# Paired selective-scan (Mamba) blocks, then a normalised gated feed-forward layer

A Trainium2 kernel in raw Bass, and a series of changes to it. Each change is traced through the code, then its result is given.

The kernel walks the sequence in chunks of 256 rows, in steps from -1 to `CH`, and splits each step into two halves, one for each of the two scan blocks. From step 0 to step `CH - 1`, each half scans one block over 16 states while the convolution, projections and softplus of the next half, and the norm and feed-forward work of an earlier chunk, are interleaved into the same 16 iterations. The scalar engine makes `dA` and the activations, gpsimd makes the B products, the vector engine runs the scans, and the tensor engine sums the states into `y` and does all projections. State tiles go round a ring of five `states` slots, `dA` round three PSUM banks, and all tensor-engine outputs except `y` round three `misc` banks with one filled and one freed count each. Work on different engines is ordered by explicit semaphore counts, most of them computed from chunk, half and state index.

## The inputs

The reference program's inputs, by name, type and shape:

~~~text
L0_attn_x: float32 [1, 8192, 512]
L0_attn_in_w1: float32 [1024, 256]
L0_attn_conv_w1: float32 [512, 4]
L0_attn_conv_b1: float32 [512]
L0_attn_xproj_w1: float32 [64, 512]
L0_attn_dt_w1: float32 [512, 32]
L0_attn_dt_b1: float32 [512]
L0_attn_A_log1: float32 [512, 16]
L0_attn_D1: float32 [512]
L0_attn_out_w1: float32 [256, 512]
L0_attn_in_w2: float32 [1024, 256]
L0_attn_conv_w2: float32 [512, 4]
L0_attn_conv_b2: float32 [512]
L0_attn_xproj_w2: float32 [64, 512]
L0_attn_dt_w2: float32 [512, 32]
L0_attn_dt_b2: float32 [512]
L0_attn_A_log2: float32 [512, 16]
L0_attn_D2: float32 [512]
L0_attn_out_w2: float32 [256, 512]
L0_ffn_w_gate: int32 [1536, 512]
L0_ffn_w_up: int32 [1536, 512]
L0_ffn_w_down: int32 [512, 1536]
~~~

## The kernel

This version passes the check below.

~~~python
from contextlib import ExitStack
import concourse.bass as bass
from concourse import mybir
ALU = mybir.AluOpType
ACT = mybir.ActivationFunctionType
F32 = mybir.dt.float32
I32 = mybir.dt.int32
P = 128
T = 256
TB = T // P
NS = 16
NQ = 2
TAPS = 4
EPS = 1e-5
WEIGHT_SCALE = 1.0 / 127.0
LOG1P_LEAD = 0.005232691452828611
LOG1P_FACTORS = [(-2.3216866366639644, 0.43240686292846314), (-1.4247358216099517, 2.702103630824708),
                 (1.009357722539173, 1.1060623827831724), (-0.08225184120489804, 3.257468775834742)]
NF = len(LOG1P_FACTORS)
MISC = 3
JOBS = {
    0: [("O", "fin"), ("Z0", "scan"), ("Z1", "scan"), ("P", "front"), ("T0", "ffn"), ("T1", "ffn"),
        ("D0", "front"), ("D1", "front"), ("G0", "ffn"), ("G1", "ffn"), ("G2", "ffn"), ("G3", "ffn"),
        ("X0", "ahead"), ("G4", "ffn"), ("X1", "ahead"), ("G5", "ffn")],
    1: [("G6", "ffn"), ("G7", "ffn"), ("G8", "ffn"), ("G9", "ffn"), ("O", "fin"), ("Z0", "scan"), ("Z1", "scan"),
        ("P", "front"), ("G10", "ffn"), ("G11", "ffn"), ("D0", "front"), ("D1", "front"), ("W0", "ffn"),
        ("W1", "ffn"), ("X0", "ahead"), ("X1", "ahead")],
}
BANK = {(h, name): (i + h * len(JOBS[0])) % MISC for h in (0, 1) for i, (name, _) in enumerate(JOBS[h])}
def ring(n, slots):
    short = next(k for k in range(slots) if (n - k * (slots - 1)) % slots == 0)
    full = n - short * (slots - 1)
    return [i % slots if i < full else (i - full) % (slots - 1) for i in range(n)]
def uses_back(slots, at):
    return next(n for n in range(1, len(slots)) if slots[at - n] == slots[at])
SLOTS = 5
SLOT = ring(NQ * NS, SLOTS)
PAIR_BANKS = 3
PAIR_BANK = ring(2 * NQ * NS, PAIR_BANKS)
def parts_of(c, h, chunks):
    if c < 0:
        return {"front", "ahead"} if h == 1 else {"ahead"}
    if c >= chunks:
        return {0: {"fin", "ffn"}, 1: {"ffn"}}[h]
    parts = {"scan"}
    if c > 0 or h == 1:
        parts.add("fin")
    if c > 0:
        parts.add("ffn")
    if c < chunks - 1 or h == 0:
        parts.add("front")
    if c < chunks - 1:
        parts.add("ahead")
    return parts
def jobs_of(c, h, chunks):
    return [(name, BANK[h, name]) for name, part in JOBS[h] if part in parts_of(c, h, chunks)]
def used_before(c, bank, chunks):
    known = c if isinstance(c, int) else 2
    n = sum(b == bank for k in range(-1, known) for h in (0, 1) for _, b in jobs_of(k, h, chunks))
    if isinstance(c, int):
        return n
    per_step = sum(b == bank for h in (0, 1) for _, b in jobs_of(2, h, chunks))
    return (c - 2) * per_step + n
class MiscJob:
    def __init__(self, c, h, name, chunks):
        sort_c = c if isinstance(c, int) else 2
        listed = [(k, n, b) for k in (0, 1) for n, b in jobs_of(sort_c, k, chunks)]
        at = [(k, n) for k, n, _ in listed].index((h, name))
        self.bank = listed[at][2]
        self.before = used_before(c, self.bank, chunks) + sum(b == self.bank for _, _, b in listed[:at])
def mamba_pair_ffn_kernel(nc, xT, x, in_wT, conv_w, conv_b, xproj_wT, dt_wT, dt_b, A_log, Dp, out_wT,
                          w_gateT, w_upT, w_downT, ident_in, out):
    L, DIM = x.shape
    DM = DIM // NQ
    KM = DM // P
    DI = in_wT[0].shape[1] // 2
    DT = DI // P
    R = dt_wT[0].shape[0]
    KD = DIM // P
    HID = w_gateT.shape[1]
    FT = HID // P
    CH = L // T
    NG = 4
    assert L % T == 0 and CH >= 5 and DT == 4 and KM == 2 and TB == 2 and FT == 12 and KD == 4
    bc_scratch = nc.dram_tensor("bc_scratch", [NQ, 2 * NS, T], F32).ap()
    with ExitStack() as ctx:
        def sb(name, shape, dt=F32):
            return ctx.enter_context(nc.sbuf_tensor(name, shape, dt))
        def sem(name):
            return ctx.enter_context(nc.semaphore(name))
        in_w = sb("in_w", [P, NQ, KM, 2 * DI])
        xproj_w = sb("xproj_w", [P, NQ, DT, R + 2 * NS])
        dt_w = sb("dt_w", [R, NQ, DI])
        out_w = sb("out_w", [P, NQ, DT, DM])
        gate_w = sb("gate_w", [P, KD, HID])
        up_w = sb("up_w", [P, KD, HID])
        down_w = sb("down_w", [P, FT, DIM])
        ident = sb("ident", [P, P])
        conv_ws = sb("conv_ws", [P, NQ, DT, TAPS])
        conv_bs = sb("conv_bs", [P, NQ, DT])
        dt_bs = sb("dt_bs", [P, NQ, DT])
        a_neg = sb("a_neg", [P, NQ, DT, NS])
        d_skip = sb("d_skip", [P, NQ, DT])
        b_rows = sb("b_rows", [P, NG, T])
        c_rows = sb("c_rows", [P, NG, T])
        states = sb("states", [P, SLOTS, DT, T])
        carry = sb("carry", [P, NQ, NS, DT])
        delta = sb("delta", [P, NQ, DT, T])
        du = sb("du", [P, NQ, DT, T])
        xc = sb("xc", [P, NQ, DT, T])
        x_in = sb("x_in", [P, NQ, KM, T])
        xh = sb("xh", [P, DT, TAPS - 1 + T])
        halo = sb("halo", [P, NQ, DT, TAPS - 1])
        tmp4 = sb("tmp4", [P, 4, T])
        th_x = sb("th_x", [P, 2, T])
        sq_2 = sb("sq_2", [P, 2, T])
        dt_sb = sb("dt_sb", [R + 2 * NS, T])
        zs = sb("zs", [P, DT, T])
        res = sb("res", [P, TB, DIM])
        xn = sb("xn", [P, TB, DIM])
        xnT = sb("xnT", [P, KD, T])
        th_g = sb("th_g", [P, 2, T])
        up_f = sb("up_f", [P, 2, T])
        hid = sb("hid", [P, FT, T])
        stats = sb("stats", [P, 2, TB, 6])
        mv = sb("mv", [P, 2, TB, 2])
        rstd = sb("rstd", [P, 2, TB])
        negm = sb("negm", [P, 2, TB])
        shift = sb("shift", [P, 2, TB])
        var_eps = sb("var_eps", [P, 2, TB])
        minus_half = sb("minus_half", [P, TB])
        minus_one = sb("minus_one", [P, TB])
        sq_bias = sb("sq_bias", [P, NF])
        eps_c = sb("eps_c", [P, TB])
        pacer = sb("pacer", [P, 1])
        dA = ctx.enter_context(nc.psum_tensor("dA", [P, PAIR_BANKS, 2, T], F32))
        y = ctx.enter_context(nc.psum_tensor("y", [P, DT, T], F32))
        misc = ctx.enter_context(nc.psum_tensor("misc", [P, MISC, 2, T], F32))
        s_w_small = sem("small_weights_loaded")
        s_w_ffn = sem("ffn_weights_loaded")
        s_prep = sem("small_weights_scaled")
        s_a = sem("A_exponentiated")
        s_ffn_prep = sem("ffn_weights_scaled")
        s_zero = sem("carry_and_halo_zeroed")
        s_x = [sem(f"x_loaded_{q}") for q in range(NQ)]
        s_res = sem("residual_loaded")
        s_bc_saved = sem("B_and_C_saved")
        s_b_row = [sem(f"B_row_loaded_{g}") for g in range(NG)]
        s_c_row = [sem(f"C_row_loaded_{g}") for g in range(NG)]
        s_stored = sem("output_stored")
        s_filled = [sem(f"misc_bank_filled_{b}") for b in range(MISC)]
        s_freed = [sem(f"misc_bank_freed_{b}") for b in range(MISC)]
        s_dA = sem("dA_ready")
        s_dbu = sem("dbu_ready")
        s_scan = sem("scan_done")
        s_prod = sem("C_times_h_done")
        s_sum = sem("y_summed")
        s_skip = sem("y_with_skip_ready")
        s_carry = sem("carry_saved")
        s_xh = sem("xh_ready")
        s_halo = sem("halo_saved")
        s_taps = sem("taps_ready")
        s_pairs = sem("tap_pairs_added")
        s_conv = sem("conv_added")
        s_xth = sem("xc_tanh_ready")
        s_xc = sem("xc_ready")
        s_exp = sem("softplus_exp_ready")
        s_sq = sem("log1p_squares_ready")
        s_fac = sem("log1p_factors_applied")
        s_delta = sem("delta_ready")
        s_du = sem("du_ready")
        s_zth = sem("z_tanh_ready")
        s_gated = sem("y_gated")
        s_stats = sem("norm_stats")
        s_mv = sem("norm_mean_var")
        s_rstd = sem("norm_rstd_steps")
        s_norm = sem("norm_applied")
        s_gth = sem("gate_tanh_ready")
        s_hid = sem("hidden_ready")
        block = ctx.enter_context(nc.Block())
        def filled(eng, job):
            eng.wait_ge(s_filled[job.bank], job.before + 1)
        def freed(eng, job):
            eng.wait_ge(s_freed[job.bank], job.before + 1)
        def bank_free_for(eng, job):
            if not (isinstance(job.before, int) and job.before == 0):
                eng.wait_ge(s_freed[job.bank], job.before)
        def over_chunks(eng, step):
            step(-1)
            step(0)
            step(1)
            with eng.Fori(2, CH - 1) as c:
                step(c)
            step(CH - 1)
            step(CH)
        def slot_of(q, s):
            return SLOT[q * NS + s]
        def pair_bank(q, s, j2):
            return PAIR_BANK[2 * (q * NS + s) + j2]
        def squares_at(k):
            return (th_x[:, :, :], sq_2[:, :, :], xh[:, 0:2, 0:T], xh[:, 2:4, 0:T])[k]
        def early(c, n):
            return isinstance(c, int) and c < n
        @block.sync
        def _(sp):
            small = [
                (in_w, in_wT, "(k p) e -> p k e"), (xproj_w, xproj_wT, "(k p) e -> p k e"),
                (out_w, out_wT, "(k p) e -> p k e"), (conv_ws, conv_w, "(k p) e -> p k e"),
                (a_neg, A_log, "(k p) e -> p k e"),
            ]
            for q in range(NQ):
                sp.dma_start(x_in[:, q, :, :], xT[q, :, 0:T].rearrange("(k p) t -> p k t", p=P)).then_inc(s_x[q], 16)
                for dst, src, how in small:
                    sp.dma_start(dst[:, q, :, :], src[q].rearrange(how, p=P)).then_inc(s_w_small, 16)
                sp.dma_start(dt_w[:, q, :], dt_wT[q]).then_inc(s_w_small, 16)
                for dst, src in ((conv_bs, conv_b), (dt_bs, dt_b), (d_skip, Dp)):
                    sp.dma_start(dst[:, q, :], src[q]).then_inc(s_w_small, 16)
            sp.dma_start(ident[:, :], ident_in).then_inc(s_w_small, 16)
            sp.dma_start(res[:, :, :], x[0:T, :].rearrange("(b p) f -> p b f", p=P)).then_inc(s_res, 16)
            sp.dma_start(gate_w[:, :, :].bitcast(I32), w_gateT.rearrange("(k p) e -> p k e", p=P)).then_inc(s_w_ffn, 16)
            sp.dma_start(up_w[:, :, :].bitcast(I32), w_upT.rearrange("(k p) e -> p k e", p=P)).then_inc(s_w_ffn, 16)
            sp.dma_start(down_w[:, :, :].bitcast(I32), w_downT.rearrange("(k p) e -> p k e", p=P)).then_inc(s_w_ffn, 16)
            def save_b_c(c, q):
                u = 2 * c + q
                freed(sp, MiscJob(c - 1 + q, 1 - q, "P", CH))
                if not early(c, 1):
                    sp.wait_ge(s_dbu, (u - 2) * NS + NS)
                    sp.wait_ge(s_prod, (u - 2) * NS + NS)
                sp.dma_start(bc_scratch[q], dt_sb[R:, :]).then_inc(s_bc_saved, 16)
                sp.wait_ge(s_bc_saved, (u + 1) * 16)
            def load_row(c, q, s, rows, loaded, used, kind):
                if s >= NG or not (early(c, 1) and q == 0):
                    sp.wait_ge(used, (2 * c + q) * NS + s - NG + 1)
                sp.dma_start(rows[:, s % NG, :], bc_scratch[q, kind * NS + s, :].partition_broadcast(P)
                             ).then_inc(loaded[s % NG], 16)
            def load_b(c, q, s):
                load_row(c, q, s, b_rows, s_b_row, s_dbu, 0)
            def load_c(c, q, s):
                load_row(c, q, s, c_rows, s_c_row, s_prod, 1)
            def half(c, q):
                parts = parts_of(2 if not isinstance(c, int) else c, q, CH)
                u = 2 * c + q
                if "scan" in parts:
                    for s in (4, 5):
                        load_b(c, q, s)
                        load_c(c, q, s - 2)
                if q == 0 and not early(c, 2):
                    sp.wait_ge(s_norm, (2 * (c - 2) + 2) * TB)
                    sp.dma_start(out[bass.ds((c - 2) * T, T), :].rearrange("(b p) f -> p b f", p=P),
                                 xn[:, :, :]).then_inc(s_stored, 16)
                if "scan" in parts:
                    for s in (6, 7, 8):
                        load_b(c, q, s)
                        load_c(c, q, s - 2)
                    if not (isinstance(c, int) and c == CH - 1):
                        filled(sp, MiscJob(c, q, "Z1", CH))
                        sp.dma_start(x_in[:, q, :, :],
                                     xT[q, :, bass.ds((c + 1) * T, T)].rearrange("(k p) t -> p k t", p=P)
                                     ).then_inc(s_x[q], 16)
                    for s in (9, 10, 11):
                        load_b(c, q, s)
                        load_c(c, q, s - 2)
                    if q == 0 and not early(c, 1):
                        sp.wait_ge(s_norm, (2 * (c - 1) + 1) * TB)
                        sp.dma_start(res[:, :, :],
                                     x[bass.ds(c * T, T), :].rearrange("(b p) f -> p b f", p=P)).then_inc(s_res, 16)
                    for s in (12, 13, 14, 15):
                        load_b(c, q, s)
                        load_c(c, q, s - 2)
                    load_c(c, q, 14)
                    load_c(c, q, 15)
                if "front" in parts:
                    nxt = (c, 1) if q == 0 else (c + 1, 0)
                    save_b_c(*nxt)
                    for s in range(NG):
                        load_b(*nxt, s)
                        if s >= 2:
                            load_c(*nxt, s - 2)
            def step(c):
                for q in (0, 1):
                    half(c, q)
            over_chunks(sp, step)
            sp.wait_ge(s_norm, 2 * CH * TB)
            sp.dma_start(out[(CH - 1) * T:, :].rearrange("(b p) f -> p b f", p=P), xn[:, :, :]).then_inc(s_stored, 16)
            sp.wait_ge(s_stored, 16 * CH)
        @block.tensor
        def _(pe):
            pe.wait_ge(s_prep, 1)
            pe.wait_ge(s_w_small, 16 * (2 * 9 + 1))
            def mm(out_, lhsT, rhs, k, n):
                return nc.tensor.matmul(out_, lhsT, rhs, start=(k == 0), stop=(k == n - 1), skip_group_check=True)
            def sum_y(c, q, s):
                u = 2 * c + q
                pe.wait_ge(s_prod, u * NS + s + 1)
                if s == 0 and not (early(c, 1) and q == 0):
                    pe.wait_ge(s_skip, u)
                for j2 in range(2):
                    last = mm(y[:, 2 * j2:2 * j2 + 2, :], ident[:, :],
                              states[:, slot_of(q, s), 2 * j2:2 * j2 + 2, :], s, NS)
                last.then_inc(s_sum, 1)
            def half(c, hh):
                kc = 2 if not isinstance(c, int) else c
                parts = parts_of(kc, hh, CH)
                u = 2 * c + hh
                qf, qn = 1 - hh, 1 - hh
                un = u + 1
                def job(name):
                    j = MiscJob(c, hh, name, CH)
                    bank_free_for(pe, j)
                    return j
                def project_in(j2, name, q, first, cc):
                    j = job(f"{name}{j2}")
                    pe.wait_ge(s_x[q], 16 * (cc + 1))
                    for i in range(2):
                        e = first + (2 * j2 + i) * P
                        for k in range(KM):
                            last = mm(misc[:, j.bank, i, :], in_w[:, q, k, e:e + P], x_in[:, q, k, :], k, KM)
                    last.then_inc(s_filled[j.bank], 1)
                def project_out():
                    j = job("O")
                    pe.wait_ge(s_gated, u)
                    for b in range(TB):
                        for k in range(DT):
                            last = mm(misc[:, j.bank, b, :], zs[:, k, b * P:(b + 1) * P], out_w[:, qf, k, :], k, DT)
                    last.then_inc(s_filled[j.bank], 1)
                def xproj():
                    j = job("P")
                    pe.wait_ge(s_xc, 2 * un + 2)
                    for k in range(DT):
                        last = mm(misc[0:R + 2 * NS, j.bank, 0, :], xproj_w[:, qn, k, :], xc[:, qn, k, :], k, DT)
                    last.then_inc(s_filled[j.bank], 1)
                def dt_proj(j2):
                    j = job(f"D{j2}")
                    freed(pe, MiscJob(c, hh, "P", CH))
                    for i in range(2):
                        e = (2 * j2 + i) * P
                        last = mm(misc[:, j.bank, i, :], dt_w[:, qn, e:e + P], dt_sb[0:R, :], 0, 1)
                    last.then_inc(s_filled[j.bank], 1)
                def turn_norm(j2):
                    j = job(f"T{j2}")
                    pe.wait_ge(s_norm, (2 * (c - 1) + 1) * TB)
                    for i in range(2):
                        for b in range(TB):
                            k = 2 * j2 + i
                            last = nc.tensor.transpose(misc[:, j.bank, i, b * P:(b + 1) * P],
                                                       xn[:, b, k * P:(k + 1) * P], ident[:, :])
                    last.then_inc(s_filled[j.bank], 1)
                def gate_up(f):
                    j = job(f"G{f}")
                    if f == 0:
                        freed(pe, MiscJob(c, 0, "T1", CH))
                        pe.wait_ge(s_ffn_prep, 3)
                    for i, w in enumerate((gate_w, up_w)):
                        for k in range(KD):
                            last = mm(misc[:, j.bank, i, :], w[:, k, f * P:(f + 1) * P], xnT[:, k, :], k, KD)
                    last.then_inc(s_filled[j.bank], 1)
                def down(b, third):
                    j = MiscJob(c, hh, f"W{b}", CH)
                    if third == 0:
                        bank_free_for(pe, j)
                    for f in range(4 * third, 4 * third + 4):
                        if b == 0:
                            pe.wait_ge(s_hid, FT * (c - 1) + f + 1)
                        last = mm(misc[:, j.bank, :, :], hid[:, f, b * P:(b + 1) * P], down_w[:, f, :], f, FT)
                    if third == 2:
                        last.then_inc(s_filled[j.bank], 1)
                for s in range(NS):
                    if "ffn" in parts and hh == 1 and s < 4:
                        gate_up(s + 6)
                    if "fin" in parts and s == 4:
                        project_out()
                    if "scan" in parts and s in (5, 6):
                        project_in(s - 5, "Z", hh, DI, c)
                    if "front" in parts and s == 7:
                        xproj()
                    if "ffn" in parts and hh == 0 and s == 8:
                        turn_norm(0)
                        turn_norm(1)
                    if "ffn" in parts and hh == 1 and s in (7, 8):
                        gate_up(s + 3)
                    if "front" in parts and s == 9:
                        dt_proj(0)
                        dt_proj(1)
                    if "ffn" in parts and hh == 1 and s >= 10:
                        down((s - 10) // 3, (s - 10) % 3)
                    if "ahead" in parts and s >= 14:
                        project_in(s - 14, "X", hh, 0, c + 1)
                    if "ffn" in parts and hh == 0 and s >= 10:
                        gate_up(s - 10)
                    if s > 0 and "scan" in parts:
                        sum_y(c, hh, s - 1)
                    if s == 0 and "fin" in parts:
                        sum_y(c - 1 + hh, qf, NS - 1)
            def step(c):
                for hh in (0, 1):
                    half(c, hh)
            over_chunks(pe, step)
        @block.scalar
        def _(act):
            act.wait_ge(s_w_small, 16 * (2 * 9 + 1))
            nc.scalar.activation(a_neg[:, :, :, :], a_neg[:, :, :, :], ACT.Exp).then_inc(s_a, 1)
            def half(c, hh):
                kc = 2 if not isinstance(c, int) else c
                parts = parts_of(kc, hh, CH)
                u = 2 * c + hh
                un = u + 1
                qn = 1 - hh
                def exps(s):
                    i = u * NS + s
                    if s == 0:
                        act.wait_ge(s_delta, 2 * (u + 1))
                    for d in range(DT):
                        at = 2 * (hh * NS + s) + d // 2
                        if d % 2 == 0 and not (early(c, 1) and at < PAIR_BANKS):
                            act.wait_ge(s_scan, 2 * i + d // 2 - uses_back(PAIR_BANK, at) + 1)
                        nc.scalar.activation(dA[:, pair_bank(hh, s, d // 2), d % 2, :], delta[:, hh, d, :], ACT.Exp,
                                             scale=a_neg[:, hh, d, s:s + 1]).then_inc(s_dA, 1)
                def save_carry(uu, q, s):
                    act.wait_ge(s_scan, 2 * (uu * NS + s + 1))
                    nc.scalar.copy(carry[:, q, s, :], states[:, slot_of(q, s), :, T - 1]).then_inc(s_carry, 1)
                def xh_halo():
                    if early(c, 0):
                        act.wait_ge(s_zero, 5 + NF)
                    else:
                        act.wait_ge(s_halo, u + 1)
                    if "front" in parts:
                        act.wait_ge(s_fac, NF * (2 * un + 2))
                    nc.scalar.copy(xh[:, :, 0:TAPS - 1], halo[:, hh, :, :]).then_inc(s_xh, 1)
                def xh_out(j2, uu, job):
                    filled(act, job)
                    act.wait_ge(s_xh, uu + 1)
                    nc.scalar.copy(xh[:, 2 * j2:2 * j2 + 2, TAPS - 1:], misc[:, job.bank, :, :]
                                   ).then_inc(s_freed[job.bank], 1)
                    act.wait_ge(s_freed[job.bank], job.before + 1)
                def save_halo():
                    nc.scalar.copy(halo[:, qn, :, :], xh[:, :, T:T + TAPS - 1]).then_inc(s_halo, 1)
                def taps(i, uu, q):
                    if not (early(c, 0) and hh == 0):
                        act.wait_ge(s_conv, 4 * uu + i)
                    for k in range(TAPS):
                        last = nc.scalar.activation(tmp4[:, k, :], xh[:, i, k:k + T], ACT.Identity,
                                                    bias=conv_bs[:, q, i:i + 1] if k == TAPS - 1 else 0.0,
                                                    scale=conv_ws[:, q, i, k:k + 1])
                    last.then_inc(s_taps, 1)
                def xc_tanh(j2):
                    act.wait_ge(s_conv, 4 * un + 2 * j2 + 2)
                    if not (early(c, 0) and j2 == 0):
                        act.wait_ge(s_xc, 2 * un + j2)
                    nc.scalar.activation(th_x[:, :, :], xh[:, 2 * j2:2 * j2 + 2, 0:T], ACT.Tanh).then_inc(s_xth, 1)
                def dt_b_c_out():
                    j = MiscJob(c, hh, "P", CH)
                    filled(act, j)
                    if not early(c, 0):
                        act.wait_ge(s_bc_saved, 16 * un)
                    nc.scalar.copy(dt_sb[:, :], misc[0:R + 2 * NS, j.bank, 0, :]).then_inc(s_freed[j.bank], 1)
                def delta_terms(j2):
                    j = MiscJob(c, hh, f"D{j2}", CH)
                    filled(act, j)
                    for i in range(2):
                        d = 2 * j2 + i
                        nc.scalar.activation(tmp4[:, d, :], misc[:, j.bank, i, :], ACT.Abs, bias=dt_bs[:, qn, d:d + 1])
                        last = nc.scalar.activation(delta[:, qn, d, :], misc[:, j.bank, i, :], ACT.Relu,
                                                    bias=dt_bs[:, qn, d:d + 1])
                    last.then_inc(s_freed[j.bank], 1)
                    act.wait_ge(s_freed[j.bank], j.before + 1)
                    u_ = tmp4[:, 2 * j2:2 * j2 + 2, :]
                    nc.scalar.activation(u_, u_, ACT.Exp, scale=-1.0).then_inc(s_exp, 1)
                def square(j2, k):
                    u_ = tmp4[:, 2 * j2:2 * j2 + 2, :]
                    if k == 0:
                        act.wait_ge(s_exp, 2 * un + j2 + 1)
                    if j2 == 1:
                        act.wait_ge(s_fac, NF * 2 * un + k + 1)
                    root = LOG1P_LEAD ** 0.5 if k == 0 else 1.0
                    nc.scalar.activation(squares_at(k), u_, ACT.Square, bias=sq_bias[:, k:k + 1], scale=root
                                         ).then_inc(s_sq, 1)
                def z_tanh(j2):
                    j = MiscJob(c, hh, f"Z{j2}", CH)
                    filled(act, j)
                    if j2 == 0 and "fin" in parts:
                        filled(act, MiscJob(c, hh, "O", CH))
                    nc.scalar.activation(zs[:, 2 * j2:2 * j2 + 2, :], misc[:, j.bank, :, :], ACT.Tanh).then_inc(s_zth, 1)
                def norm_apply(which, cc):
                    n = 2 * cc + which
                    act.wait_ge(s_rstd, 4 * (n + 1))
                    if which == 1:
                        dst, src = xn, xn
                    else:
                        dst, src = xn, res
                    if which == 0 and not early(cc, 1):
                        act.wait_ge(s_stored, 16 * cc)
                    for b in range(TB):
                        nc.scalar.activation(dst[:, b, :], src[:, b, :], ACT.Identity, bias=shift[:, which, b:b + 1],
                                             scale=rstd[:, which, b:b + 1]).then_inc(s_norm, 1)
                def turned_norm_out(j2):
                    j = MiscJob(c, hh, f"T{j2}", CH)
                    filled(act, j)
                    nc.scalar.copy(xnT[:, 2 * j2:2 * j2 + 2, :], misc[:, j.bank, :, :]).then_inc(s_freed[j.bank], 1)
                def gate_out(f):
                    cg, hg = (c, 0) if f <= 5 else (c, 1)
                    j = MiscJob(cg, hg, f"G{f}", CH)
                    filled(act, j)
                    if not (early(c, 2) and f < 2):
                        act.wait_ge(s_hid, FT * (c - 1) + f - 1)
                    nc.scalar.copy(up_f[:, f % 2, :], misc[:, j.bank, 1, :])
                    nc.scalar.activation(th_g[:, f % 2, :], misc[:, j.bank, 0, :], ACT.Tanh).then_inc(s_gth, 1)
                for s in range(NS):
                    if "scan" in parts:
                        exps(s)
                        if s > 0:
                            save_carry(u, hh, s - 1)
                    if s == 0 and "fin" in parts:
                        save_carry(u - 1, qn, NS - 1)
                    if "front" in parts:
                        if s == 0:
                            xh_out(1, un, MiscJob(c - 1 + hh, 1 - hh, "X1", CH))
                            save_halo()
                        if s in (1, 2, 3):
                            taps(s, un, qn)
                        if s in (3, 5):
                            xc_tanh((s - 3) // 2)
                        if s == 8:
                            dt_b_c_out()
                    if s == 3 and hh == 0 and not early(c, 2):
                        norm_apply(1, c - 2)
                    if "scan" in parts and s in (6, 7):
                        z_tanh(s - 6)
                    if hh == 0 and "ffn" in parts:
                        if s == 7:
                            norm_apply(0, c - 1)
                        if s == 9:
                            turned_norm_out(0)
                            turned_norm_out(1)
                        if s >= 11:
                            gate_out(s - 11)
                    if hh == 1 and "ffn" in parts:
                        if s < 5:
                            gate_out(s + 5)
                        if s in (8, 9):
                            gate_out(s + 2)
                    if "front" in parts:
                        if s == 10:
                            delta_terms(0)
                            square(0, 0)
                            square(0, 1)
                        if s == 11:
                            square(0, 2)
                            square(0, 3)
                            delta_terms(1)
                        if s in (12, 13):
                            square(1, 2 * s - 24)
                            square(1, 2 * s - 23)
                    if "ahead" in parts and s == 15:
                        xh_halo()
                        xh_out(0, u + 2, MiscJob(c, hh, "X0", CH))
                        taps(0, u + 2, hh)
            def step(c):
                for hh in (0, 1):
                    half(c, hh)
            over_chunks(act, step)
            act.wait_ge(s_rstd, 4 * 2 * CH)
            for b in range(TB):
                nc.scalar.activation(xn[:, b, :], xn[:, b, :], ACT.Identity, bias=shift[:, 1, b:b + 1],
                                     scale=rstd[:, 1, b:b + 1]).then_inc(s_norm, 1)
        @block.gpsimd
        def _(pool):
            nc.gpsimd.memset(carry[:, :, :, :], 0.0).then_inc(s_zero, 1)
            nc.gpsimd.memset(halo[:, :, :, :], 0.0).then_inc(s_zero, 1)
            nc.gpsimd.memset(minus_half[:, :], -0.5).then_inc(s_zero, 1)
            nc.gpsimd.memset(minus_one[:, :], -1.0).then_inc(s_zero, 1)
            nc.gpsimd.memset(eps_c[:, :], EPS).then_inc(s_zero, 1)
            for k, (a, _) in enumerate(LOG1P_FACTORS):
                root = LOG1P_LEAD ** 0.5 if k == 0 else 1.0
                nc.gpsimd.memset(sq_bias[:, k:k + 1], root * a).then_inc(s_zero, 1)
            pool.wait_ge(s_zero, 5 + NF)
            def rstd_steps(n):
                w = n[1]
                k = 2 * n[0] + w
                pool.wait_ge(s_mv, k + 1)
                if not (early(n[0], 1)):
                    pool.wait_ge(s_norm, (k - 2 + 1) * TB)
                nc.gpsimd.tensor_tensor(var_eps[:, w, :], mv[:, w, :, 1], eps_c[:, :], ALU.add).then_inc(s_rstd, 1)
                nc.gpsimd.tensor_tensor(negm[:, w, :], mv[:, w, :, 0], minus_one[:, :], ALU.mult).then_inc(s_rstd, 1)
                pool.wait_ge(s_rstd, 4 * k + 2)
                nc.gpsimd.tensor_tensor(rstd[:, w, :], var_eps[:, w, :], minus_half[:, :], ALU.pow).then_inc(s_rstd, 1)
                pool.wait_ge(s_rstd, 4 * k + 3)
                nc.gpsimd.tensor_tensor(shift[:, w, :], negm[:, w, :], rstd[:, w, :], ALU.mult).then_inc(s_rstd, 1)
            def half(c, hh):
                kc = 2 if not isinstance(c, int) else c
                parts = parts_of(kc, hh, CH)
                u = 2 * c + hh
                un = u + 1
                qn = 1 - hh
                def dbu_of(s):
                    i = u * NS + s
                    if s == 0:
                        pool.wait_ge(s_du, 2 * (u + 1))
                    pool.wait_ge(s_b_row[s % NG], 16 * (NS // NG * u + s // NG + 1))
                    if not (early(c, 1) and hh == 0 and s < SLOTS):
                        pool.wait_ge(s_sum, i - uses_back(SLOT, hh * NS + s) + 1)
                    rows = b_rows[:, s % NG, :].unsqueeze(1).broadcast_to([P, DT, T])
                    nc.gpsimd.tensor_tensor(states[:, slot_of(hh, s), :, :], du[:, hh, :, :], rows, ALU.mult
                                            ).then_inc(s_dbu, 1)
                def gate_y():
                    pool.wait_ge(s_skip, u)
                    nc.gpsimd.tensor_tensor(zs[:, :, :], zs[:, :, :], xc[:, qn, :, :], ALU.mult).then_inc(s_gated, 1)
                def conv_add(i):
                    n = 4 * un + i
                    pool.wait_ge(s_taps, n + 1)
                    nc.gpsimd.tensor_tensor(tmp4[:, 0:2, :], tmp4[:, 0:2, :], tmp4[:, 2:4, :], ALU.add).then_inc(s_pairs, 1)
                    pool.wait_ge(s_pairs, n + 1)
                    nc.gpsimd.tensor_tensor(xh[:, i, 0:T], tmp4[:, 0, :], tmp4[:, 1, :], ALU.add).then_inc(s_conv, 1)
                def delta_and_du(j2):
                    pair = slice(2 * j2, 2 * j2 + 2)
                    pool.wait_ge(s_fac, NF * (2 * un + j2 + 1))
                    nc.gpsimd.tensor_tensor(delta[:, qn, pair, :], delta[:, qn, pair, :], du[:, qn, pair, :], ALU.add
                                            ).then_inc(s_delta, 1)
                    pool.wait_ge(s_delta, 2 * un + j2 + 1)
                    nc.gpsimd.tensor_tensor(du[:, qn, pair, :], delta[:, qn, pair, :], xc[:, qn, pair, :], ALU.mult
                                            ).then_inc(s_du, 1)
                def hidden(f, cc, hf):
                    freed(pool, MiscJob(cc, hf, f"G{f}", CH))
                    nc.gpsimd.tensor_tensor(hid[:, f, :], th_g[:, f % 2, :], up_f[:, f % 2, :], ALU.mult).then_inc(s_hid, 1)
                for s in range(NS):
                    if "scan" in parts:
                        dbu_of(s)
                    if "front" in parts and s in (0, 2, 3, 4):
                        conv_add((0, 2, 3, 4).index(s))
                    if s == 3 and hh == 0 and not early(c, 2):
                        rstd_steps((c - 2, 1))
                    if "fin" in parts and s == 2:
                        gate_y()
                    if hh == 1 and "ffn" in parts:
                        if s < 7:
                            hidden(s + 3, c, 0 if s < 3 else 1)
                        if s in (10, 11):
                            hidden(s, c, 1)
                    if hh == 0 and "ffn" in parts:
                        if s == 6:
                            rstd_steps((c - 1, 0))
                        if s >= 13:
                            hidden(s - 13, c, 0)
                    if "front" in parts and s in (13, 15):
                        delta_and_du((s - 13) // 2)
            def step(c):
                for hh in (0, 1):
                    half(c, hh)
            over_chunks(pool, step)
            rstd_steps((CH - 1, 1))
        @block.vector
        def _(dve):
            dve.wait_ge(s_w_small, 16 * (2 * 9 + 1))
            nc.vector.tensor_scalar(in_w[:, :, :, DI:], in_w[:, :, :, DI:], 0.5, None, ALU.mult)
            nc.vector.tensor_scalar(conv_ws[:, :, :, :], conv_ws[:, :, :, :], 0.5, None, ALU.mult)
            nc.vector.tensor_scalar(conv_bs[:, :, :], conv_bs[:, :, :], 0.5, None, ALU.mult)
            dve.wait_ge(s_a, 1)
            nc.vector.tensor_scalar(a_neg[:, :, :, :], a_neg[:, :, :, :], -1.0, None, ALU.mult).then_inc(s_prep, 1)
            dve.wait_ge(s_zero, 2)
            def norm_stats(which, cc, src, job):
                k = 2 * cc + which
                freed(dve, job)
                for b in range(TB):
                    nc.vector.bn_stats(stats[:, which, b, :], src[:, b, :]).then_inc(s_stats, 1)
                dve.wait_ge(s_stats, TB * (k + 1))
                if not early(cc, 1):
                    dve.wait_ge(s_rstd, 4 * (k - 2 + 1))
                nc.vector.tensor_copy(pacer[:, :], stats[:, which, 0, 0:1])
                for b in range(TB):
                    last = nc.vector.bn_aggr(mv[:, which, b, :], stats[:, which, b, :])
                last.then_inc(s_mv, 1)
            def down_out(c, hh, b):
                j = MiscJob(c, hh, f"W{b}", CH)
                filled(dve, j)
                nc.vector.tensor_tensor(xn[:, b, :], misc[:, j.bank, :, :].rearrange("p a t -> p (a t)"),
                                        xn[:, b, :], ALU.add).then_inc(s_freed[j.bank], 1)
            def half(c, hh):
                kc = 2 if not isinstance(c, int) else c
                parts = parts_of(kc, hh, CH)
                u = 2 * c + hh
                qn = 1 - hh
                def scan(s, d):
                    i = u * NS + s
                    if d % 2 == 0:
                        dve.wait_ge(s_dA, i * DT + d + 2)
                    if d == 0:
                        dve.wait_ge(s_dbu, i + 1)
                    slot = states[:, slot_of(hh, s), d, :]
                    last = nc.vector.tensor_tensor_scan(slot, dA[:, pair_bank(hh, s, d // 2), d % 2, :], slot, carry[:, hh, s, d:d + 1],
                                                        ALU.mult, ALU.add)
                    if d % 2 == 1:
                        last.then_inc(s_scan, 1)
                def times_c(uu, q, s):
                    i = uu * NS + s
                    dve.wait_ge(s_carry, i + 1)
                    dve.wait_ge(s_c_row[s % NG], 16 * (NS // NG * uu + s // NG + 1))
                    slot = states[:, slot_of(q, s), :, :]
                    rows = c_rows[:, s % NG, :].unsqueeze(1).broadcast_to([P, DT, T])
                    nc.vector.tensor_tensor(slot, slot, rows, ALU.mult).then_inc(s_prod, 1)
                def y_skip():
                    dve.wait_ge(s_sum, u * NS)
                    for d in range(DT):
                        last = nc.vector.scalar_tensor_tensor(xc[:, qn, d, :], xc[:, qn, d, :], d_skip[:, qn, d:d + 1],
                                                              y[:, d, :], ALU.mult, ALU.add)
                    last.then_inc(s_skip, 1)
                def residual():
                    j = MiscJob(c, hh, "O", CH)
                    filled(dve, j)
                    cf = c - 1 if hh == 0 else c
                    dve.wait_ge(s_res, 16 * (cf + 1))
                    part = res[:, :, qn * DM:(qn + 1) * DM]
                    nc.vector.tensor_tensor(part, misc[:, j.bank, :, :], part, ALU.add).then_inc(s_freed[j.bank], 1)
                def z_silu(j2):
                    j = MiscJob(c, hh, f"Z{j2}", CH)
                    dve.wait_ge(s_zth, 2 * u + j2 + 1)
                    nc.vector.scalar_tensor_tensor(zs[:, 2 * j2:2 * j2 + 2, :], zs[:, 2 * j2:2 * j2 + 2, :], 1.0,
                                                   misc[:, j.bank, :, :], ALU.add, ALU.mult).then_inc(s_freed[j.bank], 1)
                def gate_silu(f):
                    j = MiscJob(c, 0 if f <= 5 else 1, f"G{f}", CH)
                    dve.wait_ge(s_gth, FT * (c - 1) + f + 1)
                    nc.vector.scalar_tensor_tensor(th_g[:, f % 2, :], th_g[:, f % 2, :], 1.0,
                                                   misc[:, j.bank, 0, :], ALU.add, ALU.mult).then_inc(s_freed[j.bank], 1)
                def xc_silu(j2):
                    dve.wait_ge(s_xth, 2 * (u + 1) + j2 + 1)
                    if j2 == 0 and "fin" in parts:
                        dve.wait_ge(s_gated, u)
                    pair = slice(2 * j2, 2 * j2 + 2)
                    nc.vector.scalar_tensor_tensor(xc[:, qn, pair, :], th_x[:, :, :], 1.0, xh[:, pair, 0:T],
                                                   ALU.add, ALU.mult).then_inc(s_xc, 1)
                def factor(j2, k):
                    un = u + 1
                    n = NF * (2 * un + j2) + k
                    dve.wait_ge(s_sq, n + 1)
                    if k > 0:
                        dve.wait_ge(s_fac, n)
                    elif "fin" in parts:
                        dve.wait_ge(s_dbu, u * NS)
                    u_ = tmp4[:, 2 * j2:2 * j2 + 2, :]
                    acc = du[:, qn, 2 * j2:2 * j2 + 2, :]
                    b_ = LOG1P_FACTORS[k][1] * (LOG1P_LEAD if k == 0 else 1.0)
                    nc.vector.scalar_tensor_tensor(acc, squares_at(k), b_, u_ if k == 0 else acc, ALU.add, ALU.mult
                                                   ).then_inc(s_fac, 1)
                for s in range(NS):
                    if "scan" in parts:
                        scan(s, 0)
                        scan(s, 1)
                    if s == 1 and "fin" in parts:
                        y_skip()
                    if s > 0 and "scan" in parts:
                        times_c(u, hh, s - 1)
                    if s == 0 and "fin" in parts:
                        times_c(u - 1, qn, NS - 1)
                    if "ffn" in parts and hh == 0 and s >= 12:
                        gate_silu(s - 12)
                    if "ffn" in parts and hh == 1:
                        if s < 6:
                            gate_silu(s + 4)
                        if s in (9, 10):
                            gate_silu(s + 1)
                    if s == 1 and hh == 0 and not early(c, 2):
                        down_out(c - 1, 1, 1)
                    if "scan" in parts:
                        scan(s, 2)
                        scan(s, 3)
                    if s == 1 and hh == 0 and not early(c, 2):
                        norm_stats(1, c - 2, xn, MiscJob(c - 1, 1, "W1", CH))
                    if "fin" in parts and s == 5:
                        residual()
                        if hh == 0:
                            norm_stats(0, c - 1, res, MiscJob(c, 0, "O", CH))
                    if "front" in parts and s in (4, 6):
                        xc_silu((s - 4) // 2)
                    if "scan" in parts and s in (7, 8):
                        z_silu(s - 7)
                    if "ffn" in parts and hh == 1 and s == 14:
                        down_out(c, 1, 0)
                    if "front" in parts and s in (11, 12, 13, 14):
                        j2, k = (s - 11) // 2, 2 * ((s - 11) % 2)
                        factor(j2, k)
                        factor(j2, k + 1)
                if isinstance(c, int) and c == 0 and hh == 1:
                    dve.wait_ge(s_w_ffn, 48)
                    for w, scale in ((gate_w, 0.5 * WEIGHT_SCALE), (up_w, WEIGHT_SCALE), (down_w, WEIGHT_SCALE)):
                        nc.vector.tensor_scalar(w[:, :, :], w[:, :, :].bitcast(I32), scale, None, ALU.mult
                                                ).then_inc(s_ffn_prep, 1)
            def step(c):
                for hh in (0, 1):
                    half(c, hh)
            over_chunks(dve, step)
            down_out(CH, 1, 1)
            norm_stats(1, CH - 1, xn, MiscJob(CH, 1, "W1", CH))
def kernel(**inputs):
    import numpy as np
    import concourse.bacc as bacc
    from concourse.bass_utils import run_bass_kernel_spmd
    get = {name.replace("L0_attn_", "").replace("L0_ffn_", ""): np.asarray(a) for name, a in inputs.items()}
    x = get["x"][0]
    dm = x.shape[1] // 2
    def both(name, turn=False):
        return np.stack([get[name + t].T if turn else get[name + t] for t in "12"])
    def per_channel(name):
        return both(name).reshape(2, -1, P).transpose(0, 2, 1)
    arrays = {
        "xT": np.stack([x[:, :dm].T, x[::-1, dm:].T]),
        "x": x,
        "in_wT": both("in_w", True), "conv_w": both("conv_w"), "conv_b": per_channel("conv_b"),
        "xproj_wT": both("xproj_w", True), "dt_wT": both("dt_w", True), "dt_b": per_channel("dt_b"),
        "A_log": both("A_log"), "Dp": per_channel("D"), "out_wT": both("out_w", True),
        "w_gateT": get["w_gate"].T, "w_upT": get["w_up"].T, "w_downT": get["w_down"].T,
        "ident_in": np.eye(P, dtype=np.float32),
    }
    nc = bacc.Bacc("TRN2", target_bir_lowering=False, num_devices=1)
    feeds, args = {}, []
    for name, a in arrays.items():
        a = np.ascontiguousarray(a)
        feeds[f"{name}_dram"] = a
        args.append(nc.dram_tensor(f"{name}_dram", a.shape, mybir.dt.from_np(a.dtype), kind="ExternalInput").ap())
    out = nc.dram_tensor("out_dram", x.shape, F32, kind="ExternalOutput").ap()
    mamba_pair_ffn_kernel(nc, *args, out)
    r = run_bass_kernel_spmd(nc, [feeds], core_ids=[0])
    return r.results[0]["out_dram"].reshape(1, *x.shape)
~~~

## The check

Each version is built for the chip and then run in the instruction-level simulator with its race detector on. The run must end, and the outputs must be finite and agree with the reference within bounds. A version can fail by a data race (a PSUM bank conflict among them), a semaphore race, a deadlock, NaN or inf, wrong values, a read of memory that it has not written, or a refusal by the build. The simulator fills memory that was never written with NaN and refuses most reads of bytes that still belong to an earlier tile.

## Change 1, to the kernel above

~~~diff
--- before.py
+++ after.py
@@ -422,9 +422,10 @@
                     if early(c, 0):
                         act.wait_ge(s_zero, 5 + NF)
                     else:
-                        act.wait_ge(s_halo, u + 1)
-                    if "front" in parts:
+                        act.wait_ge(s_halo, u)
                         act.wait_ge(s_fac, NF * (2 * un + 2))
+                    if hh == 1 or not early(c, 0):
+                        act.wait_ge(s_xc, 2 * un + 2)
                     nc.scalar.copy(xh[:, :, 0:TAPS - 1], halo[:, hh, :, :]).then_inc(s_xh, 1)
                 def xh_out(j2, uu, job):
                     filled(act, job)
~~~

The change makes `xh_halo` wait for a lower `s_halo` count, confines its `s_fac` wait to chunks from 0 on, and adds a wait on `s_xc`. Two things are to be checked: whether `save_halo`'s write of `halo[:, hh, :, :]` is complete before the copy reads it at `s_halo` of `u`, and whether every `factor` read of squares held in `xh` precedes that copy, also at `c = -1`.

`save_halo` runs once in every half with "front", first at `c = -1`, `hh = 1`. The copy in half u reads `halo[:, hh, :, :]`, which half u - 1 saved as increment u + 1, so `act.wait_ge(s_halo, u)` stops one short. From chunk 0 the `s_fac` wait stands behind it: its last increments answer squares that the strict-FIFO scalar queue took a half after that save. At `c = -1` the halo comes from the memset, under `s_zero`.

`squares_at(2)` and `squares_at(3)` lie in `xh`. At `c = -1`, `hh = 1`, `un` is 0: `square(1, 2)` and `square(1, 3)` write them at s = 13, and the matching `factor` calls raise `s_fac` to 7 and 8. `early(c, 0)` is true, so the else branch with its `s_fac` wait is skipped.

What remains beside `s_zero` is `s_xc` of 2, raised by `xc_silu(1)` from the tanh of s = 5, before any square. The copy into `xh[:, :, 0:TAPS - 1]` at s = 15 is unordered against both squares' writes and both factor reads.

Verdict: it fails with a data race.

Result: the version failed with a data race.

~~~text
RaceCondition: Single-core race (core 0)
WRITE(xh) without proper synchronization with prior op WRITE(xh) which is Activation instruction #41, but this WRITE is only synchronized with Activation instructions through #38.
Prior Instruction I-2466 : ACT Activation wait:S[log1p_factors_applied]>=3 out=[dt.float32@xh_set:[[1036, 128], [259, 2], [1, 256]]] in=[dt.float32@tmp4_set+512:[[1024, 128], [1, 512]], dt.float32@sq_bias_set+2:[[4, 128], [1, 1]], 1, 0] func=ActivationFunctionType.Square  update:S[log1p_squares_ready]++1
Current Instruction I-2471 : ACT TensorCopy wait:S[xc_ready]>=2 out=[dt.float32@xh_set:[[1036, 128], [259, 4], [1, 3]]] in=[dt.float32@halo_set+12:[[24, 128], [1, 12]]]  update:S[xh_ready]++1
~~~

## Change 2, to the kernel above

~~~diff
--- before.py
+++ after.py
@@ -35,6 +35,7 @@
     return next(n for n in range(1, len(slots)) if slots[at - n] == slots[at])
 SLOTS = 5
 SLOT = ring(NQ * NS, SLOTS)
+ADDED = {0: (), 1: (1,3,5,7,9,11,13,15)}
 PAIR_BANKS = 3
 PAIR_BANK = ring(2 * NQ * NS, PAIR_BANKS)
 def parts_of(c, h, chunks):
@@ -61,6 +62,13 @@
         return n
     per_step = sum(b == bank for h in (0, 1) for _, b in jobs_of(2, h, chunks))
     return (c - 2) * per_step + n
+def added_before(c, q, s, back=0):
+    per_step = len(ADDED[0]) + len(ADDED[1])
+    return c * per_step + (q * len(ADDED[0]) + sum(b < s for b in ADDED[q]) - back * per_step)
+def sums_before(c, q, s, back=0):
+    a = s - 1 if s in ADDED[q] else s
+    per_step = 2 * NS - len(ADDED[0]) - len(ADDED[1])
+    return c * per_step + (q * NS + a - added_before(0, q, a) - back * per_step)
 class MiscJob:
     def __init__(self, c, h, name, chunks):
         sort_c = c if isinstance(c, int) else 2
@@ -154,6 +162,7 @@
         s_dbu = sem("dbu_ready")
         s_scan = sem("scan_done")
         s_prod = sem("C_times_h_done")
+        s_add = sem("pair_of_C_times_h_added")
         s_sum = sem("y_summed")
         s_skip = sem("y_with_skip_ready")
         s_carry = sem("carry_saved")
@@ -289,14 +298,20 @@
             pe.wait_ge(s_w_small, 16 * (2 * 9 + 1))
             def mm(out_, lhsT, rhs, k, n):
                 return nc.tensor.matmul(out_, lhsT, rhs, start=(k == 0), stop=(k == n - 1), skip_group_check=True)
-            def sum_y(c, q, s):
-                u = 2 * c + q
-                pe.wait_ge(s_prod, u * NS + s + 1)
-                if s == 0 and not (early(c, 1) and q == 0):
+            def sum_y(c, q, s, back=0):
+                u = 2 * c + (q - 2 * back)
+                if s + 1 in ADDED[q]:
+                    return
+                if s in ADDED[q]:
+                    pe.wait_ge(s_add, added_before(c, q, s, back) + 1)
+                else:
+                    pe.wait_ge(s_prod, u * NS + s + 1)
+                begins = s == (1 if 1 in ADDED[q] else 0)
+                if begins and not (early(c, 1) and q == 0):
                     pe.wait_ge(s_skip, u)
                 for j2 in range(2):
                     last = mm(y[:, 2 * j2:2 * j2 + 2, :], ident[:, :],
-                              states[:, slot_of(q, s), 2 * j2:2 * j2 + 2, :], s, NS)
+                              states[:, slot_of(q, s), 2 * j2:2 * j2 + 2, :], 0 if begins else s, NS)
                 last.then_inc(s_sum, 1)
             def half(c, hh):
                 kc = 2 if not isinstance(c, int) else c
@@ -365,6 +380,8 @@
                     if third == 2:
                         last.then_inc(s_filled[j.bank], 1)
                 for s in range(NS):
+                    if s == 0 and "fin" in parts:
+                        sum_y(c, qf, NS - 1, back=1 - hh)
                     if "ffn" in parts and hh == 1 and s < 4:
                         gate_up(s + 6)
                     if "fin" in parts and s == 4:
@@ -389,8 +406,6 @@
                         gate_up(s - 10)
                     if s > 0 and "scan" in parts:
                         sum_y(c, hh, s - 1)
-                    if s == 0 and "fin" in parts:
-                        sum_y(c - 1 + hh, qf, NS - 1)
             def step(c):
                 for hh in (0, 1):
                     half(c, hh)
@@ -597,7 +612,12 @@
                         pool.wait_ge(s_du, 2 * (u + 1))
                     pool.wait_ge(s_b_row[s % NG], 16 * (NS // NG * u + s // NG + 1))
                     if not (early(c, 1) and hh == 0 and s < SLOTS):
-                        pool.wait_ge(s_sum, i - uses_back(SLOT, hh * NS + s) + 1)
+                        at = (hh * NS + s - uses_back(SLOT, hh * NS + s)) % (2 * NS)
+                        back, qb, sb_ = int(at > hh * NS + s), at // NS, at % NS
+                        if sb_ + 1 in ADDED[qb]:
+                            pool.wait_ge(s_add, added_before(c, qb, sb_ + 1, back) + 1)
+                        else:
+                            pool.wait_ge(s_sum, sums_before(c, qb, sb_, back) + 1)
                     rows = b_rows[:, s % NG, :].unsqueeze(1).broadcast_to([P, DT, T])
                     nc.gpsimd.tensor_tensor(states[:, slot_of(hh, s), :, :], du[:, hh, :, :], rows, ALU.mult
                                             ).then_inc(s_dbu, 1)
@@ -696,8 +716,14 @@
                     slot = states[:, slot_of(q, s), :, :]
                     rows = c_rows[:, s % NG, :].unsqueeze(1).broadcast_to([P, DT, T])
                     nc.vector.tensor_tensor(slot, slot, rows, ALU.mult).then_inc(s_prod, 1)
+                def add_pair(uu, q, s):
+                    if s not in ADDED[q]:
+                        return
+                    dve.wait_ge(s_prod, uu * NS + s + 1)
+                    slot = states[:, slot_of(q, s), :, :]
+                    nc.vector.tensor_tensor(slot, slot, states[:, slot_of(q, s - 1), :, :], ALU.add).then_inc(s_add, 1)
                 def y_skip():
-                    dve.wait_ge(s_sum, u * NS)
+                    dve.wait_ge(s_sum, sums_before(c, qn, NS - 1, back=1 - hh) + 1)
                     for d in range(DT):
                         last = nc.vector.scalar_tensor_tensor(xc[:, qn, d, :], xc[:, qn, d, :], d_skip[:, qn, d:d + 1],
                                                               y[:, d, :], ALU.mult, ALU.add)
@@ -761,6 +787,10 @@
                     if "scan" in parts:
                         scan(s, 2)
                         scan(s, 3)
+                        if s > 0:
+                            add_pair(u, hh, s - 1)
+                    if s == 0 and "fin" in parts:
+                        add_pair(u - 1, qn, NS - 1)
                     if s == 1 and hh == 0 and not early(c, 2):
                         norm_stats(1, c - 2, xn, MiscJob(c - 1, 1, "W1", CH))
                     if "fin" in parts and s == 5:
~~~

The change has the vector engine add eight pairs of C-times-h products per chunk for `q = 1`, so `sum_y` feeds fewer slots to `y`, and it renumbers the dependent waits. Two things are to be checked: whether `dbu_of`'s `s_add` and `s_sum` thresholds cover the last read of each `states` slot it overwrites, and whether `y_skip`'s `sums_before` count is reached exactly when `y` is fully accumulated.

For `q = 1` an even s is last read by the vector add of pair s + 1, an odd s by `sum_y`. `dbu_of` finds the slot's former user and chooses alike. In half (c, 1), s = 8 takes slot 0 from s = 4; pair 5 is the chunk's third add, and `added_before(c, 1, 5) + 1` is 8c + 3. Next, s = 9 takes slot 1 from s = 5, the half's third sum: 24c + 16 + 2 + 1. Pair 5 is added in vector iteration 6, before `scan(8, 0)`, so the wait closes no circle. Over the chunk edge `back` subtracts 8 or 24: half (c, 0), s = 0 waits for 8(c - 1) + 7, the add of pair 13.

A chunk gives 16 + 8 = 24 sums. `y_skip` waits for 24c + 16 in half (c, 1) and for 24c in half (c, 0), the exact totals through the direction it reads. `begins` falls on s = 0 or s = 1, carries the start flag and, after half (0, 0), waits for `s_skip` of u, so no later sum touches `y` before `y_skip` has read it.

Verdict: it passes the check.

Result: the version passed the check.

## Change 3, on top of change 2

~~~diff
--- before.py
+++ after.py
@@ -540,31 +540,34 @@
                         norm_apply(1, c - 2)
                     if "scan" in parts and s in (6, 7):
                         z_tanh(s - 6)
+                    if hh == 0 and "ffn" in parts and s == 8:
+                        norm_apply(0, c - 1)
+                    if "front" in parts and s == 7:
+                        dt_b_c_out()
+                    if "front" in parts and s == 9:
+                        delta_terms(0)
                     if hh == 0 and "ffn" in parts:
-                        if s == 7:
-                            norm_apply(0, c - 1)
-                        if s == 9:
+                        if s == 10:
                             turned_norm_out(0)
                             turned_norm_out(1)
-                        if s >= 11:
-                            gate_out(s - 11)
+                        if s >= 12:
+                            gate_out(s - 12)
                     if hh == 1 and "ffn" in parts:
                         if s < 5:
-                            gate_out(s + 5)
-                        if s in (8, 9):
-                            gate_out(s + 2)
+                            gate_out(s + 4)
+                        if s in (8, 10, 11):
+                            gate_out({8: 9, 10: 10, 11: 11}[s])
                     if "front" in parts:
-                        if s == 10:
-                            delta_terms(0)
+                        if s == 9:
                             square(0, 0)
                             square(0, 1)
-                        if s == 11:
+                        if s == 10:
                             square(0, 2)
                             square(0, 3)
                             delta_terms(1)
-                        if s in (12, 13):
-                            square(1, 2 * s - 24)
-                            square(1, 2 * s - 23)
+                        if s in (11, 12):
+                            square(1, 2 * s - 22)
+                            square(1, 2 * s - 21)
                     if "ahead" in parts and s == 15:
                         xh_halo()
                         xh_out(0, u + 2, MiscJob(c, hh, "X0", CH))
@@ -573,10 +576,6 @@
                 for hh in (0, 1):
                     half(c, hh)
             over_chunks(act, step)
-            act.wait_ge(s_rstd, 4 * 2 * CH)
-            for b in range(TB):
-                nc.scalar.activation(xn[:, b, :], xn[:, b, :], ACT.Identity, bias=shift[:, 1, b:b + 1],
-                                     scale=rstd[:, 1, b:b + 1]).then_inc(s_norm, 1)
         @block.gpsimd
         def _(pool):
             nc.gpsimd.memset(carry[:, :, :, :], 0.0).then_inc(s_zero, 1)
~~~

The change reschedules the scalar engine's norm, delta, square and gate work among the iterations and removes the normalization that followed `over_chunks`. Two things are to be checked: whether `delta_terms(0)`, now ahead of `turned_norm_out`, waits for a `D0` fill that the tensor engine can issue while `T0` and `T1` hold their `misc` banks, and whether `s_norm` still reaches `2 * CH * TB` for the last store.

In half (c, 0) `P`, `T0`, `T1`, `D0` and `D1` use `misc` banks 0, 1, 2, 0 and 1. `D0` needs bank 0 back from `P`, which `dt_b_c_out` frees earlier, and the turns need `s_norm` from `norm_apply(0, c - 1)`, issued at s = 8. The tensor engine thus fills `D0` while banks 1 and 2 are held, and `delta_terms(0)` is served. `s_norm` gets `TB` from CH calls with `which` 0 and CH - 1 with `which` 1, so `sp.wait_ge(s_norm, 2 * CH * TB)` never passes; but that stands at the very end.

The prologue breaks first. At `c = -1`, `hh = 1` the added line calls `dt_b_c_out()` at s = 7, and the kept `if s == 8:` calls it again. Both use the same `P` job, the second fill of bank 2, so both wait for `s_filled[2]` of 2, and `early(c, 0)` skips `s_bc_saved`.

Two scalar copies write all of `dt_sb` with no wait on the first's completion between them. The first also frees bank 2 for `D0`, which the second copy may then read.

Verdict: it fails with a data race.

Result: the version failed with a data race.

~~~text
RaceCondition: Single-core race (core 0)
WRITE(dt_sb) without proper synchronization with prior op WRITE(dt_sb) which is Activation instruction #24, but this WRITE is only synchronized with Activation instructions through #23.
Prior Instruction I-2324 : ACT TensorCopy wait:S[misc_bank_filled_2]>=2 out=[dt.float32@dt_sb_set:[[256, 64], [1, 256]]] in=[dt.float32@misc_set+1024:[[1536, 64], [1, 256]]]  update:S[misc_bank_freed_2]++1
Current Instruction I-2326 : ACT TensorCopy wait:S[misc_bank_filled_2]>=2 out=[dt.float32@dt_sb_set:[[256, 64], [1, 256]]] in=[dt.float32@misc_set+1024:[[1536, 64], [1, 256]]]  update:S[misc_bank_freed_2]++1
~~~
